# A change to a kernel

A Trainium2 kernel in raw Bass. Each change is traced through the code before it is run; then its result is given, and at the end why.

## The inputs

From the reference program:

~~~python
kernel_name = 'mk_vit_tower_d1_tok_img512_r4_1c4fde'
~~~

The reference program's inputs, by name, type and shape:

~~~text
x: float32 [8, 512, 64, 2]
L0_tok_w1: float32 [64, 8]
L0_tok_w2: float32 [64, 8]
L0_tok_w3: float32 [64, 64]
L0_tok_w4: float32 [64, 8]
L0_tok_w5: float32 [64, 8]
L0_tok_w6: float32 [64, 64]
L0_tok_w7: float32 [64, 8]
L0_tok_w8: float32 [64, 8]
L0_tok_w9: float32 [64, 64]
L0_tok_w10: float32 [64, 8]
L0_tok_w11: float32 [64, 8]
L0_tok_w12: float32 [64, 64]
L0_tok_alpha: float32 [1]
L0_tok_gamma: float32 [1]
L0_attn_norm_g: float32 [128]
L0_attn_norm_b: float32 [128]
L0_attn_W_in: float32 [256, 128]
L0_attn_W_res: float32 [256, 256]
L0_attn_A: float32 [256]
L0_attn_W_B: float32 [256, 128]
L0_attn_w_delta: float32 [128]
L0_attn_b_delta: float32 []
L0_attn_ro_g: float32 [256]
L0_attn_ro_b: float32 [256]
L0_attn_W_ro: float32 [128, 256]
L0_attn_b_ro: float32 [128]
L0_attn_W_gate: float32 [128, 128]
L0_attn_b_gate: float32 [128]
L0_ffn_Wa: float32 [3, 160, 160]
L0_ffn_ba: float32 [3, 160]
L0_ffn_Ws: float32 [3, 160, 160]
L0_ffn_bs: float32 [3, 160]
~~~

## The kernel

This version passes the check below. Parts that the changes do not touch are left out, as marked.

~~~python
from contextlib import ExitStack
import numpy as np
import concourse.bass as bass
from concourse import mybir
F32 = mybir.dt.float32
F16 = mybir.dt.float16
BF16 = mybir.dt.bfloat16
I32 = mybir.dt.int32
ALU = mybir.AluOpType
ACT = mybir.ActivationFunctionType
AX_X = mybir.AxisListType.X
B, L, C = 8, 512, 64
D = C // 8
P = 128
NA = 4
NQ = L // P
NT = NQ * B
H = 256
NH = H // P
# ... lines 20 to 22 left out
AHEAD = 9
ROW = P // NA
STACK = 3
PV = C + 2
# ... lines 27 to 31 left out
MATS = COLS_AT + 3 * NH + 3
# ... lines 33 to 41 left out
def build(nc, x, w_wall, w_mats, w_rows, out):
    ctx = ExitStack()
    with ctx:
        def sb(name, shape, dt=F32):
            return ctx.enter_context(nc.sbuf_tensor(name, shape, dt))
        def sem(name):
            return ctx.enter_context(nc.semaphore(name))
# ... lines 49 to 53 left out
        mats = sb("mats", [P, MATS])
        res_raw = mats[:, 0:NH * H]
        in_raw = mats[:, 512:768]
        b_raw = mats[:, 768:1024]
        ro_raw = mats[:, 1024:1280].rearrange("p (m k) -> p m k", m=NH)
        gate_t = mats[:, GATE_AT:GATE_AT + P + 1]
        a_cols, ro_g_cols, ro_b_cols = (mats[:, COLS_AT + n * NH:COLS_AT + n * NH + NH] for n in range(3))
        cols = mats[:, COLS_AT + 3 * NH:COLS_AT + 3 * NH + 3]
# ... lines 62 to 73 left out
        b_t = sb("b_t", [P, H])
# ... lines 75 to 83 left out
        SSM_LEN = NH * (NQ + 1) * B * P
        keep = sb("keep", [P, SSM_LEN + 2 * P])
        values = keep[:, 0:B * NQ * NA * VW // 2].bitcast(F16).rearrange("p (n a w) -> p n a w", a=NA, w=VW)
        q_stack = keep[:, B * NQ * NA * VW // 2:B * NQ * NA * VW // 2 + B * L // 2].bitcast(F16).rearrange("p (b l) -> p b l", b=B)
# ... lines 88 to 118 left out
        x_hat = sb("x_hat", [P, P])
        x_hat_t = sb("x_hat_t", [P, P])
        gate_pre = sb("gate_pre", [P, P])
        h_all = sb("h_all", [P, NT, P])
        gate_all = sb("gate_all", [P, NT, P])
# ... lines 124 to 131 stand in the diff
        kp_hi = kp[:, :].bitcast(BF16).rearrange("p (m b two) -> p m b two", m=NH, two=2)[:, :, :, 1]
        kp_lo = sb("kp_lo", [P, NH * B], F16)
        carry_id = sb("carry_id", [P, P], F16)
        carry_id_top = sb("carry_id_top", [P, P], BF16)
        keep_row = sb("keep_row", [P, P])
        delta = sb("delta", [P, NT])
        sp_tmp = sb("sp_tmp", [P, 3, NT])
# ... lines 139 to 146 left out
        ssm = keep[:, 0:SSM_LEN].rearrange("p (m q n) -> p m q n", m=NH, q=NQ + 1)
# ... lines 148 to 152 left out
        PS = ctx.enter_context(nc.psum_tensor("PS", [P, 8, 512], F32))
        PRE = [PS[:, i, :].rearrange("p (r m t b) -> p r m t b", r=REGIONS, m=NH, b=B) for i in range(2)]
        X = [PS[:, 2 + a, :] for a in range(NA)]
        TURNED16 = X[0].bitcast(F16)[:, 0:P]
        OUT = PS[:, 6, 0:NA * PV].rearrange("p (a w) -> p a w", a=NA)
# ... lines 158 to 163 stand in the diff
        x_loaded = [sem(f"x_loaded_{b}") for b in range(B)]
        const_ready = sem("const_ready")
        ballast_ready = sem("ballast_ready")
        bounds_turned = sem("bounds_turned")
        bounds_spread = sem("bounds_spread")
# ... lines 169 to 178 left out
        b_t_ready = sem("b_t_ready")
# ... lines 180 to 215 left out
        xn_ready = sem("xn_ready")
        gated = sem("gated")
        gate_raw = sem("gate_raw")
        gate_ready = sem("gate_ready")
# ... lines 220 to 226 left out
        sigma_ready = sem("sigma_ready")
        sigma_half = sem("sigma_half")
        sp_step = sem("sp_step")
        sp_ready = sem("sp_ready")
        k_cols_free = sem("k_cols_free")
# ... lines 232 to 238 stand in the diff
        r_mean_ready = sem("r_mean_ready")
        r_squared = sem("r_squared")
        r_var_ready = sem("r_var_ready")
        r_dev_ready = sem("r_dev_ready")
        readout_scaled = sem("readout_scaled")
# ... lines 244 to 262 left out
        FREE, TWO_FREE, FOUR_FREE, EIGHT_FREE, ROWS_FREE = 1, 2, 4, 8, NH * B
# ... lines 264 to 267 left out
        def tiles_at(work, p, newest):
            for lag in range(3):
                j = newest - lag
                if 0 <= j < NT:
                    work(p + STEPS * lag, j)
        def of_a(p, first, step):
            a = (p - first) // step
            return a if 0 <= a < NA and p == first + a * step else None
# ... lines 276 to 279 left out
        def over_border(j):
            return j >= AHEAD and (j - AHEAD) % REGIONS == REGIONS - 1
        def half_q(c):
            return c // 2
        FIRST_DECAY = NT - AHEAD + 1
        FIRST_READ = FIRST_DECAY + 1
        LAGS = 5
        IN_SCAN = (BODIES - FIRST_READ) * 4
        FULL = NT - B
        SPLIT = NT - B + B // 2
# ... lines 290 to 295 stand in the diff
        def gate_of(j):
            return gate_all[:, j, :] if j < FULL else gate_last[:, j - FULL, :]
        sums_last = [one[:, FULL:NT, :] for one in (h_all, gate_all)]
        def last_quarter(j):
            pair, late = (j - FULL) % (B // 2), (j - FULL) // (B // 2)
            return pair * 2 * P + late * P
        def fed_for(j):
            return (j // 4 if j < FULL else 2 * (NQ - 1) + (j - FULL) // 2 if j < SPLIT else 2 * NQ - 1) * 8 + 8
        def body_readouts(readout, t, i):
            n = (i - FIRST_READ) * 4 + t // 4
            active = range(LAGS) if not isinstance(i, int) else range(min(LAGS, n + 1))
            readout(t % 4, n, (t // 4) % 2, active)
        def rest_of_readouts(readout):
            for n in range(IN_SCAN, NT + LAGS - 1):
                for u in range(4):
                    readout(u, n, n % 2, range(max(0, n - NT + 1), LAGS), alone=True)
# ... lines 312 to 317 left out
        block = ctx.enter_context(nc.Block())
        @block.sync
        def _(sp):
            sp.dma_start(wall[:, :], w_wall).then_inc(wall_loaded, 16)
            for b in range(B):
# ... lines 323 to 328 stand in the diff
                    sp.dma_start(h_last[rows_to, half * B // 2:half * B // 2 + B // 2, :],
                                 h_all[rows_from, FULL + side:NT:2, :]).then_inc(halves_moved, 16)
            sp.wait_ge(gate_scaled, NT)
            for half in range(2):
                for side in range(2):
                    rows_to, rows_from = (slice(n * HALF, n * HALF + HALF) for n in (side, half))
                    sp.dma_start(gate_last[rows_to, half * B // 2:half * B // 2 + B // 2, :],
                                 gate_all[rows_from, FULL + side:NT:2, :]).then_inc(halves_moved, 16)
            for j in range(0, FULL):
                sp.wait_ge(r_out, j + 1)
                sp.dma_start(out_v[:, tile_q(j):tile_q(j) + 1, j % B:j % B + 1, :], gate_all[:, j:j + 1, :]).then_inc(out_done, 16)
            for j in range(FULL, NT):
                sp.wait_ge(r_out, j + 1)
                pair = (j - FULL) % (B // 2)
                first = L - P + (j - FULL) // (B // 2) * HALF
                for side in range(2):
                    sp.dma_start(out[2 * pair + side, first:first + HALF, :], gate_last[side * HALF:side * HALF + HALF, j - FULL, :]
                                 ).then_inc(out_done, 16)
            sp.wait_ge(out_done, 16 * (NT + B))
        @block.gpsimd
        def _(pool):
            g = nc.gpsimd
            for one in start_free:
                pool.sem_inc(one, FREE)
            for two in start_two_free:
                pool.sem_inc(two, TWO_FREE)
            for eight in (read_piece, ssm_done):
                pool.sem_inc(eight, EIGHT_FREE)
# ... lines 357 to 371 left out
            g.memset(xn[:, :, 0:1], 0.0)
# ... lines 373 to 377 left out
            def root(first, last, n):
                pool.wait_ge(sc_step, n)
                g.tensor_tensor(s_two[:, first:last], s_col[:, first:last], minus_half[:, :].to_broadcast([P, last - first]), ALU.pow
# ... lines 381 to 390 left out
            def gate_scale(j):
                pool.wait_ge(norm_ready, j + 1)
                if j > 1:
                    pool.wait_ge(gate_raw, j - 1)
# ... lines 395 to 397 left out
            def work(p, j):
                i = j + p // STEPS - AHEAD
# ... lines 400 to 405 left out
            def mixes():
                pool.wait_ge(mix_made, 1)
                pool.wait_ge(scaled, 2)
                for b in range(B):
                    last = g.tensor_scalar(mix_s[:, b, :], mix[:, :], inv_s[:, b:b + 1], None, ALU.mult)
                last.then_inc(mix_ready, 1)
# ... lines 412 to 419 left out
            for j in range(AHEAD - 1):
# ... lines 421 to 424 left out
            for i in range(FIRST_DECAY):
                for p in range(STEPS):
                    tiles_at(work, p, i + AHEAD)
            def readout(u, n, e, active, alone=False):
                def blend_ends(j):
# ... lines 430 to 437 left out
                    g.tensor_tensor(now, r_base, r_diff, ALU.add).then_inc(h2_ready, 1)
                if 3 in active and u == 0 and n <= IN_SCAN:
                    blend_ends(n - 3)
                if 1 in active and u == 2:
                    j = n - 1
                    pool.wait_ge(r_squared, 2 * j + 2)
                    g.tensor_tensor(r_var[:, :], r_ss[:, 1 - e, :], r_eps[:, :], ALU.add).then_inc(r_var_ready, 1)
# ... lines 445 to 448 left out
                if 3 in active and u == 2:
# ... lines 450 to 454 left out
                    g.tensor_tensor(ln_small[:, s, 0:1], ln_mv[:, s, 1:2], eps_col[:, :], ALU.add).then_inc(ln_var_ready, 1)
# ... lines 456 to 462 left out
                if 2 in active and u == 3 and not alone:
# ... lines 464 to 470 left out
                    g.tensor_tensor(r_base, r_act[:, e, 1, :], now, ALU.add).then_inc(r_base_ready, 1)
            pool.wait_ge(h_ready, NT)
            pool.wait_ge(gate_scaled, NT)
# ... lines 474 to 481 left out
        def _(act):
            a_ = nc.scalar
            act.dma_start(mats[:, :], w_mats).then_inc(mats_loaded, 16)
            act.dma_start(rows[:, :], w_rows.to_broadcast([P, ROWS])).then_inc(rows_loaded, 16)
            act.preload_act_table(ACT.Exp)
            def square(b):
                act.wait_ge(x_loaded[b], 16)
                a_.activation(h_all[:, b * NQ:b * NQ + NQ, :].rearrange("p n c -> p (n c)"), x_t[:, b, :], ACT.Square, accum_out=energy[:, b:b + 1]).then_inc(squared, 1)
            def evacuate(b, k):
# ... lines 491 to 493 left out
                if k < 2:
                    if b > 0:
                        act.wait_ge(stacked, n - 3)
                    a_.activation(rounded[:, k, :], PS[:, n % 2, :], ACT.Identity, scale=sign_s[:, k, b:b + 1],
                                  bias=k_bias[:, b:b + 1] if k else 0.0).then_inc(rounded_ready, 1)
                else:
                    if n == 2:
                        act.wait_ge(const_ready, 3)
                    v1 = values[:, b * NQ + 2 * (k - 2):b * NQ + 2 * (k - 2) + 2, :, 0:C].rearrange("p n a c -> p (n a) c")
                    a_.activation(v1, PS[:, n % 2, :].rearrange("p (a c) -> p a c", c=C), ACT.Identity, scale=s_col[:, b:b + 1]
# ... lines 504 to 508 left out
            def weights_of(j, a):
# ... lines 510 to 513 left out
                a_.activation(prob[:, a, :], X[a], ACT.Exp, scale=e_of[j % B])
            def high_part(j, a):
                if j > 0:
                    act.wait_ge(pv_done, (j - 1) * NA + a + 1)
                a_.activation(prob_hi[:, a, :], X[a], ACT.Exp, scale=e_of[j % B]).then_inc(prob_ready, 1)
            def heads(j):
                act.wait_ge(coef_ready, j + 1)
                for k in range(2):
                    last = a_.activation(o_mul[:, k, :], OUT[:, 2 * k, 0:C], ACT.Copy, scale=coef[:, 2 * k:2 * k + 1])
                last.then_inc(o_ready, 1)
            def hat_taken(j):
# ... lines 525 to 528 left out
                a_.activation(x_hat_t[:, :], MISC[:, 0:P], ACT.Copy).then_inc(hat_copied, 1)
                a_.activation(xn[:, b, 1 + q * P:1 + q * P + P], MISC[:, 0:P], ACT.Identity, scale=cols[:, 0:1], bias=cols[:, 1:2]
                              ).then_inc(xn_ready, 1)
            def gate_tanh(j):
                act.wait_ge(gate_raw, j + 1)
                a_.activation(gate_all[:, j, :], gate_pre[:, :], ACT.Tanh, scale=0.5).then_inc(gate_ready, 1)
            def gate_half(j):
                act.wait_ge(gate_ready, j + 1)
                a_.activation(gate_all[:, j, :], gate_all[:, j, :], ACT.Identity, scale=0.5, bias=half_col[:, :]).then_inc(gate_scaled, 1)
            def work(p, j):
                a = of_a(p, 8, 2)
                if a is not None:
                    weights_of(j, a)
                a = of_a(p, 9, 2)
                if a is not None:
# ... lines 544 to 546 left out
                if p == (30 if j == NT - 1 else hat_slot(33, j)) and j >= AHEAD - 1:
                    gate_tanh(j)
                if p == (31 if j == NT - 1 else hat_slot(36, j)) and j >= AHEAD - 1:
                    gate_half(j)
            def scan(t, i, r):
                act.wait_ge(pre_ready, i * STEPS + (t + 1))
                pre = PRE[t % 2][:, r, :, t // 2, :]
                a_.activation(y16[:, :].rearrange("p (m b) -> p m b", m=NH), pre, ACT.Tanh, scale=back).then_inc(y16_ready, 1)
                a_.activation(ys[:, :, bass.ds(i * STEPS + (1 + t), 1)].rearrange("p (m b) o -> p m (b o)", m=NH), pre,
                              ACT.Tanh, scale=back).then_inc(acted, 1)
                a_.activation(kp[:, :].rearrange("p (m b) -> p m b", m=NH), pre, ACT.Copy, scale=keep_scale
# ... lines 558 to 567 left out
            for j in range(AHEAD - 1):
# ... lines 569 to 594 left out
            for p in range(8, STEPS):
                work(p, AHEAD - 1)
                if p == 13:
                    gate_tanh(AHEAD - 2)
            act.wait_ge(wt_ready, 2)
            back = act.alloc_register("back")
# ... lines 601 to 611 stand in the diff
                    tiles_at(work, t, i + AHEAD)
            def decay(n):
                c, m = n // 2, n % 2
                act.wait_ge(spread, 4 * c + 4)
                a_.activation(ssm[:, m, 1 + c // 2, (c % 2) * 4 * P:(c % 2) * 4 * P + 4 * P], PS[:, 2 + c % 4, :], ACT.Exp,
                              scale=a_cols[:, m:m + 1]).then_inc(decayed, 1)
            def readout(u, n, e, active, alone=False):
                def norm(j, s):
# ... lines 620 to 622 left out
                    a_.activation(gate_of(j),
                                  h_of(j), ACT.Identity,
                                  scale=ln_small[:, s, 0:1], bias=ln_small[:, s, 2:3]).then_inc(r_out, 1)
                def gelu(j):
                    act.wait_ge(readout_scaled, j + 1 + TWO_FREE)
                    act.wait_ge(h2_ready, j - 1 + TWO_FREE)
                    a_.activation(r_act[:, e, :, :], r_pre[:, e, :, :], ACT.Gelu).then_inc(r_gelu, 1)
                def mean_of(j, r, e):
                    act.wait_ge(read_piece, j * 4 + 2 * r + 2 + EIGHT_FREE)
                    a_.activation(r_mean[:, e, r:r + 1], PS[:, read_banks(j, e) + r, 3 * P:3 * P + 1], ACT.Copy).then_inc(r_mean_ready, 1)
                def spread_of(j, r, e):
# ... lines 634 to 636 left out
                    pairs = PS[:, read_banks(j, e) + r, 0:NH * P].rearrange("p (m n) -> p m n", m=NH)
                    a_.activation(r_sq, pairs, ACT.Square, bias=r_mean[:, e, r:r + 1], accum_out=r_ss[:, e, r:r + 1]
# ... lines 639 to 647 left out
                    mean_of(n, 0, e)
                if 4 in active and u == 3:
                    norm(n - 4, e)
            act.wait_ge(sp_step, 4)
            a_.activation(sp_tmp[:, 0, FULL:NT], sp_tmp[:, 0, FULL:NT], ACT.Exp, scale=-1.0).then_inc(sp_ready, 1)
# ... lines 653 to 658 stand in the diff
            for i in range(FIRST_READ, BODIES):
                for t in range(STEPS):
                    scan(t, i, i % REGIONS)
                    if i == FIRST_READ and t < 2:
                        decay(STEPS - 2 + t)
                    if i == FIRST_READ and t == 2:
# ... lines 665 to 668 left out
        def _(dve):
# ... lines 670 to 675 left out
            def patterns():
# ... lines 677 to 679 left out
                for k, (row, size) in enumerate(((STACK + 2 * D, D), (STACK + D, D), (0, STACK - 1), (STACK - 1, 1))):
                    v.reduce_sum(picked[:, k, :], at[:, :, row:row + size], AX_X)
                seq(v.tensor_scalar(picks[:, 0, 0, 0:1], ident[:, 0:1], 1.0, None, ALU.mult))
                seq(v.reduce_sum(pat[:, :], picked[:, :, :], AX_X))
                v.tensor_scalar(sign[:, :], pat[:, 0:2], 2.0, -1.0, ALU.mult, ALU.add)
# ... lines 685 to 694 left out
            def squared_scales(first, last, group):
                dve.wait_ge(energy_summed, group + 1)
                v.tensor_scalar(s_col[:, first:last], MISC[:, first:last], col_max[:, :], 4.0, ALU.mult, ALU.max).then_inc(sc_step, 1)
            def scales(first, last, group):
                size = last - first
                at = slice(first, last)
# ... lines 701 to 710 left out
                v.scalar_tensor_tensor(k_bias[:, at], up[:, at], -1.0, shift_pat[:, :].to_broadcast([P, size]), ALU.mult, ALU.add)
                v.scalar_tensor_tensor(e_col[:, at], inv_s[:, at], float(D) ** -0.5, inv_s[:, at], ALU.mult, ALU.mult
                                       ).then_inc(scaled, 1)
            def stack(b, k):
                n_ = b * 4 + k
                dve.wait_ge(rounded_ready, n_ + 1)
                if k < 2:
                    out_, exact = (q_stack, k_stack)[k][:, b, :], pick_s[:, k, b:b + 1]
                    v.scalar_tensor_tensor(out_, PS[:, n_ % 2, :], exact, rounded[:, k, :], ALU.mult, ALU.subtract).then_inc(stacked, 1)
                else:
                    vals = values[:, b * NQ + 2 * (k - 2):b * NQ + 2 * (k - 2) + 2, :, :].rearrange("p n a w -> p (n a) w")
                    v.scalar_tensor_tensor(vals[:, :, PV:VW], PS[:, n_ % 2, :].rearrange("p (a c) -> p a c", c=C), s_col[:, b:b + 1],
# ... lines 723 to 726 left out
            def row_bounds():
# ... lines 728 to 731 left out
                v.scalar_tensor_tensor(setup[:, 18:19], setup[:, 20:21], NORM_MAX, setup[:, 21:22], ALU.mult, ALU.add
# ... lines 733 to 738 left out
            def input_rows(t, i):
                if (t, i) == (9, 0):
                    v.tensor_scalar(inv_a[:, :], a_row, 1e-8, None, ALU.add).then_inc(inv_a_step, 1)
# ... lines 742 to 746 left out
                if (t, i) == (6, 3):
                    dve.wait_ge(inv_a_step, 5)
                    v.scalar_tensor_tensor(b_t[:, :], b_raw, -1.0, inv_a[:, :], ALU.mult, ALU.mult).then_inc(b_t_ready, 1)
            def readout_gains():
                for m in range(NH):
                    last = v.tensor_scalar(ro_s[:, m, :], ro_raw[:, m, :], ro_g_cols[:, m:m + 1], float(H) ** 0.5, ALU.mult, ALU.mult)
                last.then_inc(ro_scaled, 1)
# ... lines 754 to 759 left out
            def take_bounds():
                dve.wait_ge(bounds_spread, 1)
                dve.wait_ge(rows_loaded, 16)
                v.tensor_tensor(setup[:, 12:13], SPREAD[:, 3:4], b_delta_col, ALU.add)
# ... lines 764 to 794 left out
            def readout_weights():
# ... lines 796 to 800 left out
                v.tensor_tensor(ro_row[:, :], PS[:, 0, P:2 * P], b_ro_row, ALU.add).then_inc(wt_ready, 1)
# ... lines 802 to 824 left out
            def queries(j):
                b, q = j % B, j // B
                dve.wait_ge(shift_turned, j + 1)
                v.tensor_tensor(q_tile[:, :], TURNED16, q_stack[:, b, q * P:q * P + P], ALU.add).then_inc(q_ready, 1)
# ... lines 829 to 832 left out
            def head_sums(j):
                dve.wait_ge(o_ready, j + 1)
                for k in range(2):
                    last = v.scalar_tensor_tensor(h_all[:, j, k * C:k * C + C], OUT[:, 2 * k + 1, 0:C], coef[:, 2 * k + 1:2 * k + 2],
                                                  o_mul[:, k, :], ALU.mult, ALU.add)
                last.then_inc(h_ready, 1)
            def moments(j):
# ... lines 840 to 848 left out
                v.tensor_scalar(small[:, sl, 1:2], mean_var[:, sl, 1:2], EPS, None, ALU.add).then_inc(stat_ready, 1)
# ... lines 850 to 856 left out
            def hat_copy(j):
# ... lines 858 to 860 left out
                v.tensor_copy(x_hat_t[:, :], MISC[:, 0:P]).then_inc(hat_copied, 1)
            def normed(j):
                b, q = j % B, j // B
                v.tensor_scalar(xn[:, b, 1 + q * P:1 + q * P + P], MISC[:, 0:P], cols[:, 0:1], cols[:, 1:2], ALU.mult, ALU.add).then_inc(xn_ready, 1)
            def difference(j):
                b, q = j % B, j // B
                now, last = (xn[:, b, 1 + q * P - back:1 + q * P - back + P] for back in range(2))
                dst = xd[:, :].rearrange("p (q t b) -> p q t b", q=2, b=B)
                dve.wait_ge(xn_ready, j + 1)
                v.scalar_tensor_tensor(dst[:, q % 2, :, b], last, -KEEP, now, ALU.mult, ALU.add).then_inc(xd_ready, 1)
            def gate_in(j):
# ... lines 872 to 876 left out
                v.scalar_tensor_tensor(gate_pre[:, :], MISC[:, 0:P], small[:, j % 2, 4:5], b_gate_row, ALU.mult, ALU.add
                                       ).then_inc(gate_raw, 1)
# ... lines 879 to 918 left out
            def softplus_step(k, cols, step, exp_ready):
# ... lines 920 to 924 left out
                if k == 0:
                    one = v.tensor_scalar(z, z, setup[:, 12:13], None, ALU.add)
                elif k == 1:
                    one = v.tensor_scalar(square, z, -1.0, None, ALU.mult)
                elif k == 2:
                    one = v.tensor_scalar(delta[:, cols], z, 0.0, None, ALU.max)
                elif k == 3:
                    one = v.tensor_tensor(small_exp, z, square, ALU.max)
                elif k == 4:
                    one = v.tensor_scalar(square, small_exp, 2.0, None, ALU.add)
                elif k == 5:
                    one = v.reciprocal(square, square)
                elif k == 6:
                    one = v.tensor_tensor(ratio, small_exp, square, ALU.mult)
                elif k == 7:
                    one = v.tensor_tensor(square, ratio, ratio, ALU.mult)
                elif k == 8:
                    one = v.tensor_scalar(series, square, 1.0 / 15, None, ALU.mult)
                elif k < 15:
                    one = v.scalar_tensor_tensor(series, series, 1.0 / (2 * (15 - k) + 1), square, ALU.add, ALU.mult)
                elif k == 15:
                    one = v.scalar_tensor_tensor(series, series, 1.0, ratio, ALU.add, ALU.mult)
                else:
                    one = v.scalar_tensor_tensor(delta[:, cols], series, 2.0, delta[:, cols], ALU.mult, ALU.add)
                one.then_inc(step, 1)
            def softplus_first(t, i):
# ... lines 951 to 953 left out
                if (t, i) == (5, 16):
                    dve.wait_ge(gate_raw, FULL)
# ... lines 956 to 959 left out
            def softplus(t, i):
# ... lines 961 to 963 left out
                if (t, i) == (14, FIRST_DECAY - 1):
                    dve.wait_ge(gate_raw, NT)
# ... lines 966 to 972 left out
            def sigma_row(m, j, at, size, done):
                col = tile_q(j) * P + at
                row = ys[:, bass.ds(m * B + j % B, 1), bass.ds(col + 1, size)].rearrange("p o n -> p (o n)")
                v.tensor_tensor_scan(row, keep_row[:, 0:size], row, ys[:, bass.ds(m * B + j % B, 1), bass.ds(col, 1)]
                                     .rearrange("p o n -> p (o n)"), ALU.mult, ALU.add).then_inc(done, 1)
# ... lines 978 to 1005 left out
            def last_sums(n, at, size, done):
# ... lines 1007 to 1009 left out
                first = raw[:, 0:1] if at == 0 else dst[:, (at - 1) // HALF, (at - 1) % HALF:(at - 1) % HALF + 1]
                v.tensor_tensor_scan(dst[:, at // HALF, at % HALF:at % HALF + size], keep_row[:, 0:size], raw[:, 1 + at:1 + at + size], first,
                                     ALU.mult, ALU.add).then_inc(done, 1)
            def half(n):
                dve.wait_ge(sigma_ready, (FULL - B + n // NH) * NH + NH + ROWS_FREE)
                last_sums(n, 0, HALF, sigma_half)
            def third(n):
                dve.wait_ge(sigma_half, n + 1)
                last_sums(n, HALF, THIRD, sigma_third)
# ... lines 1019 to 1040 left out
            for j in range(AHEAD - 1):
# ... lines 1042 to 1083 left out
            hat(AHEAD - 2)
            hat_copy(AHEAD - 2)
            normed(AHEAD - 2)
            difference(AHEAD - 2)
            readout_weights()
            gate_in(AHEAD - 2)
            for a in range(NA - 1):
                low_part(AHEAD - 1, a)
            for i in range(FIRST_DECAY):
                for t in range(STEPS):
# ... lines 1094 to 1096 left out
                    tiles_at(work, t, i + AHEAD)
# ... lines 1098 to 1102 left out
            def scale_reads(j, r, e):
                dve.wait_ge(r_dev_ready, j + 1 + FREE)
                dve.wait_ge(r_gelu, j - 1 + TWO_FREE)
                return v.scalar_tensor_tensor(r_pre[:, e, r, :], PS[:, read_banks(j, e) + r, 2 * P:3 * P],
                                              r_dev[:, e, r:r + 1], ro_row[:, :], ALU.mult, ALU.add)
            def ssm_row(s, c):
                if half_q(c) == NQ - 1:
                    row = c % 2 * 4 + s % 4
# ... lines 1111 to 1116 stand in the diff
                elif not (isinstance(c, int) and c == 0):
# ... lines 1118 to 1125 stand in the diff
            def recur(s, c):
                m, k = s // 4, s % 4
                n = c * 8 + s
# ... lines 1129 to 1143 stand in the diff
                dve.wait_ge(h2_ready, j + TWO_FREE)
                v.tensor_tensor(r_diff, r_act[:, e, 0, :], r_act[:, e, 1, :], ALU.subtract).then_inc(r_diff_ready, 1)
                v.tensor_tensor(r_base, r_act[:, e, 1, :], now, ALU.add).then_inc(r_base_ready, 1)
                dve.wait_ge(r_diff_ready, j + 1)
                dve.wait_ge(gate_scaled, NT)
# ... lines 1149 to 1152 left out
                v.tensor_tensor(now, r_base, r_diff, ALU.add).then_inc(h2_ready, 1)
            def readout(u, n, e, active, alone=False):
                if 0 in active and alone and u < 2:
                    for row in range(2):
                        n_row = (n - SPLIT) * 4 + u * 2 + row
                        dve.wait_ge(sigma_third, n_row + 1)
                        last_sums(n_row, HALF + THIRD, THIRD, sigma_last)
# ... lines 1160 to 1176 left out
            dve.wait_ge(pv_done, NA * NT)
            v.memset(ssm[:, :, 0, :].rearrange("p m (b n) -> p m b n", b=B)[:, :, :, P - 1:P], 0.0).then_inc(ssm_zeroed, 1)
            dve.wait_ge(ssm_zeroed, 1)
            for t in range(STEPS):
                scan(t, FIRST_DECAY, FIRST_DECAY % REGIONS)
                sigma(t, FIRST_DECAY)
                softplus(t, FIRST_DECAY)
                if t >= 4:
                    dve.wait_ge(decayed, 2 if t < 8 else 4)
                    feed((t - 4) % 8, (t - 4) // 8)
            for i in range(FIRST_READ, BODIES):
                for t in range(STEPS):
                    scan(t, i, i % REGIONS)
                    sigma(t, i)
                    if i == FIRST_READ and t == 3:
                        dve.wait_ge(decayed, 2 * 2 * NQ)
                    n = (i - FIRST_READ) * 4 + t // 4
                    if t % 4 == 0 and n > 1:
                        scale_reads(n - 2, 1, n % 2).then_inc(readout_scaled, 1)
                    f = FED_EARLY + (i - FIRST_READ) * 8 + t // 2
                    if t % 2 == 0 and f <= 8 * 2 * NQ:
                        recur((f - 1) % 8, (f - 1) // 8)
                    elif t % 2 == 1 and f < 8 * 2 * NQ:
# ... lines 1200 to 1203 left out
        def _(pe):
            t_ = nc.tensor
            def project(b, k):
                n = b * 4 + k
                bank = PS[:, n % 2, :]
# ... lines 1209 to 1212 left out
                if k < 2:
                    t_.matmul(bank, wall[:, k * P:k * P + P], x_t[:, b, :], start=True, stop=True).then_inc(projected, 1)
                else:
                    for one in range(2):
                        at = (2 * (k - 2) + one) * P
                        last = t_.matmul(bank[:, one * H:one * H + H], x_t[:, b, at:at + P], wall[:, 2 * P:], start=one == 0, stop=True,
                                         skip_group_check=True)
                    last.then_inc(projected, 1)
            def sum_energy(first, last, group):
                pe.wait_ge(squared, last)
                t_.matmul(MISC[:, first:last], ones[:, :], energy[:, first:last], start=True, stop=True).then_inc(energy_summed, 1)
            def sum_readout():
                pe.wait_ge(ro_scaled, 1)
                pe.wait_ge(stacked, 4 * B)
                for m in range(NH):
                    t_.matmul(PS[:, 0, 0:P], ones[:, :], ro_s[:, m, :], start=m == 0, stop=m == 1, skip_group_check=True)
                for m in range(NH):
                    last = t_.matmul(PS[:, 0, P:2 * P], ro_b_cols[:, m:m + 1].to_broadcast([P, P]), ro_raw[:, m, :], start=False, stop=m == 1,
                                     skip_group_check=True)
                last.then_inc(ro_summed, 1)
            def keep_clock(bank, size=512):
                t_.matmul(bank[:, 0:size], ident16[:, :], ballast[:, 0:size], start=True, stop=True, skip_group_check=True)
            def clock_bank(n, times):
                pe.wait_ge(stacked, 4 * B - 1 + n)
                for one in range(times):
                    keep_clock(PS[:, n, :])
            def rows(a):
                return slice(a * ROW, a * ROW + ROW)
            def score(j, a):
# ... lines 1242 to 1246 left out
                t_.matmul(X[a], q_stack[rows(a), b, q * P:q * P + P], k_stack[rows(a), b, :], start=True, stop=True
                          ).then_inc(scored, 1)
            def turn_shift(j):
                pe.wait_ge(shift_ready, j + 1)
                t_.transpose(TURNED16, shift_rows[:, :], ident16[:, :]).then_inc(shift_turned, 1)
            def turn_scores(j):
                b = j % B
                pe.wait_ge(q_ready, j + 1)
                for k in range(NQ):
                    for a in range(NA):
                        last = t_.matmul(X[a][:, k * P:k * P + P], k_stack[rows(a), b, k * P:k * P + P], q_tile[rows(a), :],
                                         start=k == 0, stop=k == NQ - 1, skip_group_check=True)
                last.then_inc(turned_ready, 1)
            def weigh_high(j, a):
# ... lines 1261 to 1266 left out
                for k in range(NQ):
                    lhs, vals = prob_hi[:, a, k * P:k * P + P], values[:, b * NQ + k, a, :]
                    t_.matmul(OUT[:, a, :], lhs, vals[:, 0:PV], start=a == 0 and k == 0, stop=False, skip_group_check=True)
                    t_.matmul(OUT[:, a, 0:C], lhs, vals[:, PV:VW], start=False, stop=False, skip_group_check=True)
            def weigh_low(j, a):
                b = j % B
                pe.wait_ge(prob_lo_ready, j * NA + a + 1)
                for k in range(NQ):
                    last = t_.matmul(OUT[:, a, :], prob_lo[:, a, k * P:k * P + P], values[:, b * NQ + k, a, 0:PV], start=False,
                                     stop=a == NA - 1 and k == NQ - 1, skip_group_check=True)
                last.then_inc(pv_done, 1)
            def turn_hat(j):
                pe.wait_ge(hat_ready, j + 1)
                if j > 0:
                    pe.wait_ge(gate_raw, j)
                t_.transpose(MISC[:, 0:P], x_hat[:, :], ident[:, :]).then_inc(hat_turned, 1)
            def gate(j):
                pe.wait_ge(hat_copied, j + 1)
                pe.wait_ge(xn_ready, j + 1)
                t_.matmul(MISC[:, 0:P + 1], x_hat_t[:, :], gate_t, start=True, stop=True).then_inc(gated, 1)
            def work(p, j):
# ... lines 1288 to 1294 left out
                for a in range(NA):
                    if p == ((12, 14, 18, 18) if over_border(j) else (12, 14, 15, 18) if j < AHEAD else (11, 13, 16, 18))[a]:
# ... lines 1297 to 1304 left out
            def scan(t, i, r):
                n = i * STEPS + (t + 1)
                dst = PRE[t % 2][:, r, :, t // 2, :]
                def spread_out(wts, st):
                    for k in range(NH):
                        for m in range(NH):
                            t_.matmul(dst[:, m, :], wts[:, k, m * P:m * P + P], st[:, k * B:k * B + B], start=False, stop=False,
                                      skip_group_check=True)
                pe.wait_ge(y16_ready, n)
                spread_out(res_hi, y16)
                spread_out(res_lo, y16)
# ... lines 1316 to 1322 stand in the diff
                spread_out(res_hi, y_lo)
                pe.wait_ge(kp_lo_ready, n)
                t_.matmul(dst, carry_id[:, :], kp_lo[:, :].rearrange("p (m b) -> p m b", m=NH), start=False, stop=True,
                          skip_group_check=True).then_inc(pre_ready, 1)
            def fill(m, par, i, r, regions=2):
                src = xd[:, :].rearrange("p (i t two b) -> p i two t b", i=2 * B, two=2, b=B)
                first = i % (2 * B)
                t_.matmul(PRE[par][:, r:r + regions, m, :, :], in_t[:, m * P:m * P + P], src[:, first:first + regions, par, :, :],
                          start=r == 0 and m == 0, stop=True, skip_group_check=True)
# ... lines 1332 to 1343 left out
            def turn_bounds():
                pe.wait_ge(bounds_ready, 1)
                t_.matmul(X[1][0:3, 0:P], setup[:, 16:19], ident[:, :], start=True, stop=True).then_inc(bounds_turned, 1)
            def spread_bounds():
                pe.wait_ge(amax_ready, 1)
                pe.wait_ge(cvec_ready, 1)
                t_.matmul(SPREAD[:, 0:3], ones[0:3, :], bound_diag[0:3, :], start=True, stop=True, skip_group_check=True)
                t_.matmul(SPREAD[:, 3:4], ones[:, :], setup[:, 11:12], start=False, stop=True, skip_group_check=True
# ... lines 1352 to 1359 stand in the diff
                    if early and (t == 3 or not behind):
                        pad(SPARE, 240)
                        pad(SPARE, 220)
                elif t == 1:
                    if early and not behind:
# ... lines 1365 to 1369 left out
                        pad(X[1], 240 if t == 4 and behind else 440)
                        if t == 6 or not fill_at:
                            pad(X[1], 500)
                elif t == 7:
                    if tile:
                        pad(X[1], 150)
# ... lines 1376 to 1381 stand in the diff
                    pe.wait_ge(prob_ready, j * NA + 1)
                    pad(X[0], 440)
                    if t == (11 if border else 12):
                        pad(X[0], 240)
                    if t == 14 and not border:
                        pad(X[0], 440)
                if early and not tile and (4 <= t <= 7 or t >= 11):
                    pe.wait_ge(prob_ready, NT * NA)
# ... lines 1390 to 1396 left out
            t_.matmul(X[0], ones[:, :], wall_sq, start=True, stop=True).then_inc(walls_summed, 1)
# ... lines 1398 to 1414 left out
            for j in range(AHEAD - 1):
                turn_scores(j)
                if j == 0:
                    for n in range(4):
                        keep_clock(MISC, 256)
                    project(1, 0)
                    project(1, 1)
                    for n in range(8):
                        keep_clock(MISC, 256)
                if j + 1 < B:
                    project(j + 1, 2)
                if j == AHEAD - 2:
                    sum_readout()
                if j > 0:
                    pe.wait_ge(gate_raw, j - 1)
                    for n in range(4):
                        keep_clock(MISC, 256)
# ... lines 1432 to 1458 left out
                if j > 0:
                    pe.wait_ge(gate_raw, j)
                    for n in range(2):
                        keep_clock(MISC, 256)
            turn_scores(AHEAD - 1)
            for n in range(4):
                keep_clock(PS[:, 1, :])
            turn_hat(AHEAD - 2)
            for n in range(3):
                keep_clock(PS[:, 1, :])
            weigh_high(AHEAD - 1, 0)
            gate(AHEAD - 2)
            for n in range(4):
                keep_clock(PS[:, 1, :])
            weigh_high(AHEAD - 1, 1)
            for n in range(4):
                keep_clock(PS[:, 1, :])
            weigh_high(AHEAD - 1, 2)
# ... lines 1477 to 1479 left out
            fill(1, 0, 0, 0, 1)
            for i in range(FIRST_DECAY):
                for t in range(STEPS):
                    if t == 15 and i % REGIONS == REGIONS - 1:
                        pe.wait_ge(xd_ready, min(i + AHEAD, NT))
# ... lines 1485 to 1496 stand in the diff
                    pe.wait_ge(decayed, 2 * (c - 4) + 2)
                dst = PS[:, 2 + c % 4, (n % 4) * P:(n % 4) * P + P]
                if n >= FULL:
                    dst = PS[:, 2 + c % 4, :].rearrange("p (k h s n) -> p k h s n", h=2, s=2, n=HALF)[:, n % 4 // 2, :, n % 2, :]
                t_.matmul(dst, delta[:, n:n + 1].to_broadcast([P, P]), ident[:, :],
                          start=True, stop=True).then_inc(spread, 1)
            def read_one(r, m, j, e):
                bank = PS[:, read_banks(j, e) + r, :]
                if j < FULL:
                    src = ys[:, m * B + j % B, 1 + (j // B) * P:1 + (j // B) * P + P] if r == 0 else ssm[:, m, j // B + 1, (j % B) * P:(j % B) * P + P]
                else:
                    at = last_quarter(j)
                    src = sums_last[m][:, j - FULL, :] if r == 0 else ssm[:, m, NQ, at:at + P]
                if m == 0:
                    t_.transpose(bank[:, 0:P], src, ident[:, :])
                one = t_.matmul(bank[:, NH * P:NH * P + P + 1], src, ro_pair[:, m, :], start=m == 0, stop=m == NH - 1, skip_group_check=True)
                if m == 1:
                    one = t_.transpose(bank[:, P:2 * P], src, ident[:, :])
                one.then_inc(read_piece, 1)
            def readout(u, n, e, active, alone=False):
                if 1 in active and u == 0:
                    read_one(1, 1, n - 1, 1 - e)
                if 0 in active and u == 1:
# ... lines 1520 to 1525 left out
                    if alone and n == IN_SCAN:
                        pe.wait_ge(ssm_done, NT * NH + EIGHT_FREE)
# ... lines 1528 to 1531 left out
                    if alone or n < 4 or n >= FULL:
                        keep_clock(PS[:, read_banks(n, e), :])
                    read_one(0, 0, n, e)
                if 0 in active and u == 2:
                    read_one(0, 1, n, e)
                if 0 in active and u == 3:
                    pe.wait_ge(ssm_done, fed_for(n) + EIGHT_FREE)
                    if alone or n < 4 or n >= FULL:
# ... lines 1540 to 1546 stand in the diff
                scan_body(t, FIRST_DECAY, FIRST_DECAY % REGIONS)
                if t == 12:
# ... lines 1549 to 1556 stand in the diff
                    if i == FIRST_READ and t == 0:
                        pe.wait_ge(decayed, 12)
                    if i == FIRST_READ and t == 2:
                        for n in range(2):
# ... lines 1561 to 1569 stand in the diff
    get = lambda name: np.asarray(inputs[name])
    wall = np.zeros((P, 2 * P + NA * C), np.float32)
    for a, (q, k, v) in enumerate(((0, 0, 0), (0, 1, 1), (1, 1, 1), (1, 0, 0))):
        w_q, w_k, w_v = (get(f"L0_tok_w{3 * a + n + 1}") for n in range(3))
        for g in range(3):
# ... lines 1575 to 1582 left out
    mats = np.concatenate([by_rows(attn("W_res").T), attn("W_in").T, attn("W_B").T, by_rows(attn("W_ro").T), attn("W_gate").T,
                           np.zeros((P, 1), np.float32), halves("A"), halves("ro_g"), halves("ro_b"),
# ... lines 1585 to 1587 left out
    assert mats.shape == (P, MATS)
    return {"in_wall": wall, "in_mats": np.ascontiguousarray(mats), "in_rows": rows}
# ... lines 1590 to 1600 left out
~~~

## The check

Each version is built for the chip and then run in the instruction-level simulator with its race detector on. The run must end, and the outputs must be finite and agree with the reference within bounds. A version can fail by a data race, a semaphore race, a deadlock, NaN or inf, wrong values, a read of memory that it has not written, or a refusal by the build. The simulator fills memory that was never written with NaN and refuses most reads of bytes that still belong to an earlier tile.

## Change 1, to the kernel above

~~~diff
--- before.py
+++ after.py
@@ -124,8 +124,10 @@
         xn = sb("xn", [P, B, 1 + L])
         xd = sb("xd", [P, 2 * P * B])
         z_all = sb("z_all", [P, NT])
-        h_last = sb("h_last", [P, B, P])
-        gate_last = sb("gate_last", [P, B, P])
+        last = sb("last", [P, NH, B, P])
+        h_last, gate_last = last[:, 0, :, :], last[:, 1, :, :]
+        drives = sb("drives", [P, NH, 2 * B + B // 2, P])
+        late_drives = mats[:, 0:B * P].rearrange("p (m k n) -> p m k n", m=NH, n=P)
         y16 = sb("y16", [P, NH * B], F16)
         y_lo = sb("y_lo", [P, NH * B], F16)
         kp = sb("kp", [P, NH * B])
@@ -158,6 +160,7 @@
         SPARE = PS[:, 6, NA * PV:512]
         MISC = PS[:, 7, :]
         SPREAD = MISC[:, 288:292]
+        DRIVE = MISC[:, 512 - NH * P:512]
         wall_loaded = sem("wall_loaded")
         mats_loaded = sem("mats_loaded")
         rows_loaded = sem("rows_loaded")
@@ -232,7 +235,8 @@
         spread = sem("spread")
         decayed = sem("decayed")
         ssm_zeroed = sem("ssm_zeroed")
-        ssm_fed = sem("ssm_fed")
+        drive_made = sem("drive_made")
+        drive_taken = sem("drive_taken")
         ssm_scaled = sem("ssm_scaled")
         ssm_done = sem("ssm_done")
         read_piece = sem("read_piece")
@@ -290,6 +294,22 @@
         HALF = P // 2
         THIRD = HALF // 2
         FED_EARLY = STEPS - 4
+        FIRST_DRIVE = 4
+        LATE_DRIVE = FIRST_DRIVE + AHEAD - 2
+        def drives_of(j):
+            q, b = j // B, j % B
+            if q == 0:
+                return last[:, :, b, :]
+            if j < NT - B // 2:
+                return drives[:, :, j - B, :]
+            return late_drives[:, :, b - B // 2, :]
+        def drive_count(j):
+            return 2 * j + 2 if j < LATE_DRIVE else 2 * (j - LATE_DRIVE) + 1 if j < 2 * LATE_DRIVE else j + 1
+        def early_drive(i):
+            return i - FIRST_DRIVE if FIRST_DRIVE <= i < FIRST_DRIVE + LATE_DRIVE else None
+        def late_drive(i):
+            j = i + AHEAD - 2
+            return j if LATE_DRIVE <= j < NT - 1 else None
         assert IN_SCAN == SPLIT
         def h_of(j):
             return h_all[:, j, :] if j < FULL else h_last[:, j - FULL, :]
@@ -323,6 +343,7 @@
                 sp.dma_start(x_t[:, b, :], x[:, b, :]).then_inc(x_loaded[b], 16)
             out_v = out.rearrange("b (q p) c -> p q b c", p=P)
             sp.wait_ge(h_ready, NT)
+            sp.wait_ge(ssm_done, B * NH + EIGHT_FREE)
             for half in range(2):
                 for side in range(2):
                     rows_to, rows_from = (slice(n * HALF, n * HALF + HALF) for n in (side, half))
@@ -601,11 +622,18 @@
             act.reg_load(back, setup[0:1, 7:8].bitcast(I32))
             keep_scale = act.alloc_register("keep_scale")
             act.reg_load(keep_scale, setup[0:1, 24:25].bitcast(I32))
+            def take_drive(j):
+                act.wait_ge(drive_made, drive_count(j))
+                a_.activation(drives_of(j), DRIVE.rearrange("p (m n) -> p m n", m=NH), ACT.Copy).then_inc(drive_taken, 1)
             for i in range(FIRST_DECAY):
                 for t in range(STEPS):
                     scan(t, i, i % REGIONS)
                     if t == 5 and i < AHEAD - 1:
                         gate_half(i)
+                    if t == 2 and early_drive(i - 1) is not None:
+                        take_drive(early_drive(i - 1))
+                    if t == 7 and late_drive(i) is not None:
+                        take_drive(late_drive(i))
                     if (t, i) == (7, 17):
                         act.wait_ge(sp_first, 4)
                         a_.activation(sp_tmp[:, 0, 0:FULL], sp_tmp[:, 0, 0:FULL], ACT.Exp, scale=-1.0).then_inc(sp_first_ready, 1)
@@ -653,6 +681,8 @@
             act.wait_ge(pv_done, NA * NT)
             for t in range(STEPS):
                 scan(t, FIRST_DECAY, FIRST_DECAY % REGIONS)
+                if t == 0:
+                    take_drive(NT - 1)
                 if t >= 2:
                     decay(t - 2)
             act.wait_ge(k_cols_free, 1)
@@ -1111,6 +1141,8 @@
                     pairs = ssm[:, s // 4, NQ, :].rearrange("p (k h s n) -> p k h s n", h=2, s=2, n=HALF)
                     return pairs[:, row // 2, :, row % 2, :]
                 return ssm[:, s // 4, half_q(c) + 1, (c % 2) * 4 * P + (s % 4) * P:(c % 2) * 4 * P + (s % 4) * P + P]
+            def drive_row(s, c):
+                return drives_of(half_q(c) * B + c % 2 * 4 + s % 4)[:, s // 4, :]
             def feed(s, c):
                 if s > 0:
                     recur(s - 1, c)
@@ -1118,8 +1150,8 @@
                     recur(7, c - 1)
                 feed_scaled(s, c)
             def feed_scaled(s, c):
-                dve.wait_ge(ssm_fed, c * 8 + s + 1)
-                fed = PS[:, 6 + s % 2, 0:P]
+                dve.wait_ge(drive_taken, drive_count(half_q(c) * B + c % 2 * 4 + s % 4))
+                fed = drive_row(s, c)
                 if half_q(c) == NQ - 1:
                     fed = fed.rearrange("p (h n) -> p h n", h=2)
                 v.scalar_tensor_tensor(fed, ssm_row(s, c), 1.0, fed, ALU.subtract, ALU.mult).then_inc(ssm_scaled, 1)
@@ -1129,15 +1161,16 @@
                 row = ssm_row(s, c)
                 dve.wait_ge(ssm_scaled, n + 1)
                 dve.wait_ge(ssm_done, n - 7 + EIGHT_FREE)
+                fed = drive_row(s, c)
                 first = ssm[:, m, half_q(c), (c % 2) * 4 * P + k * P + P - 1:(c % 2) * 4 * P + k * P + P]
                 if half_q(c) == NQ - 1:
-                    v.tensor_tensor_scan(row[:, 0, :], row[:, 0, :], PS[:, 6 + s % 2, 0:HALF], first, ALU.mult, ALU.add
+                    v.tensor_tensor_scan(row[:, 0, :], row[:, 0, :], fed[:, 0:HALF], first, ALU.mult, ALU.add
                                          ).then_inc(ssm_halved, 1)
                     dve.wait_ge(ssm_halved, n - 8 * 2 * (NQ - 1) + 1)
-                    v.tensor_tensor_scan(row[:, 1, :], row[:, 1, :], PS[:, 6 + s % 2, HALF:P], row[:, 0, HALF - 1:HALF], ALU.mult, ALU.add
+                    v.tensor_tensor_scan(row[:, 1, :], row[:, 1, :], fed[:, HALF:P], row[:, 0, HALF - 1:HALF], ALU.mult, ALU.add
                                          ).then_inc(ssm_done, 1)
                 else:
-                    v.tensor_tensor_scan(row, row, PS[:, 6 + s % 2, 0:P], first, ALU.mult, ALU.add).then_inc(ssm_done, 1)
+                    v.tensor_tensor_scan(row, row, fed, first, ALU.mult, ALU.add).then_inc(ssm_done, 1)
             def blend(j, e):
                 now = h_of(j)
                 dve.wait_ge(r_gelu, j + 1 + TWO_FREE)
@@ -1316,7 +1349,7 @@
                 pe.wait_ge(kp_ready, n)
                 t_.matmul(dst, carry_id_top[:, :], kp_hi, start=False, stop=False,
                           skip_group_check=True)
-                zeros = 112 if i < FIRST_DECAY else 0
+                zeros = 112 if i != FIRST_DECAY else 0
                 if zeros:
                     t_.matmul(PS[:, t % 2, 0:zeros], ident16[:, :], ballast[:, 0:zeros], start=False, stop=False, skip_group_check=True)
                 pe.wait_ge(lo_ready, n)
@@ -1352,8 +1385,28 @@
                           ).then_inc(bounds_spread, 1)
             def pad(at, size):
                 t_.matmul(at[:, 0:size], ident16[:, :], ballast[:, 0:size], start=False, stop=True, skip_group_check=True)
+            def drive(j):
+                b, q = j % B, j // B
+                pe.wait_ge(b_t_ready, 1)
+                if drive_count(j) > 1:
+                    pe.wait_ge(drive_taken, drive_count(j) - 1)
+                pe.wait_ge(xn_ready, j + 1)
+                for m in range(NH):
+                    one = t_.matmul(DRIVE[:, m * P:m * P + P], b_t[:, m * P:m * P + P], xn[:, b, 1 + q * P:1 + q * P + P],
+                                    start=True, stop=True, skip_group_check=True)
+                one.then_inc(drive_made, 1)
             def pads(t, i):
                 j = i + AHEAD
+                if t == 6 and late_drive(i) is not None:
+                    drive(late_drive(i))
+                    return
+                if t == 10 and early_drive(i) is not None:
+                    pe.wait_ge(gate_raw, j - 1)
+                    drive(early_drive(i))
+                    return
+                if t == 14 and j == NT:
+                    drive(NT - 1)
+                    return
                 tile, early, fill_at = j < NT, j <= NT, i % REGIONS < 2 and t in (4, 5, 8, 9)
                 border, behind = i % REGIONS == REGIONS - 1, i % REGIONS == 0
                 if t in (2, 3):
@@ -1376,6 +1429,8 @@
                 elif t in (8, 9, 10):
                     if early:
                         pe.wait_ge(gate_raw, j - 1)
+                        if late_drive(i) is not None:
+                            pe.wait_ge(drive_taken, drive_count(late_drive(i)))
                         for n in range(2 if fill_at else 4):
                             pad(MISC, 245)
                 elif tile and t > 10 and (t < 15 or not border):
@@ -1485,12 +1540,6 @@
                     scan_body(t, i, i % REGIONS)
                     pads(t, i)
                     tiles_at(work, t, i + AHEAD)
-            def feed(s, c):
-                m, k = s // 4, s % 4
-                pe.wait_ge(ssm_done, c * 8 + (s - 1) + EIGHT_FREE)
-                t_.matmul(PS[:, 6 + s % 2, 0:P], b_t[:, m * P:m * P + P],
-                          xn[:, (c % 2) * 4 + k, 1 + half_q(c) * P:1 + half_q(c) * P + P],
-                          start=True, stop=True).then_inc(ssm_fed, 1)
             def spread_delta(n):
                 c = n // 4
                 if c >= 4:
@@ -1540,7 +1589,6 @@
                         keep_clock(PS[:, read_banks(n, e) + 1, :])
                     read_one(1, 0, n, e)
             pe.wait_ge(pv_done, NA * NT)
-            pe.wait_ge(b_t_ready, 1)
             pe.sem_inc(k_cols_free, 1)
             pe.wait_ge(sp_first, 17)
             for t in range(STEPS):
@@ -1549,8 +1597,6 @@
                     pe.wait_ge(sp_step, 17)
                 spread_delta(2 * t)
                 spread_delta(2 * t + 1)
-                if t >= 4:
-                    feed((t - 4) % 8, (t - 4) // 8)
             for i in range(FIRST_READ, BODIES):
                 for t in range(STEPS):
                     scan_body(t, i, i % REGIONS)
@@ -1561,9 +1607,6 @@
                             keep_clock(PS[:, 3, :])
                     if i == FIRST_READ and t == 4:
                         pe.wait_ge(decayed, 2 * 2 * NQ)
-                    f = FED_EARLY + (i - FIRST_READ) * 8 + t // 2
-                    if t % 2 == 0 and f < 8 * 2 * NQ:
-                        feed(f % 8, f // 8)
                     body_readouts(readout, t, i)
             rest_of_readouts(readout)
 def pack(inputs):
~~~

### Trace

1. The diff, hunk by hunk.
 - Buffers: `h_last` and `gate_last` become halves of one `last`. `drives` [P, 2, 20, P] is new. `late_drives` views `mats[:, 0:1024]`.
 - PSUM: `DRIVE` = bank 7, columns 256:512.
 - Semaphores: `ssm_fed` goes; `drive_made` and `drive_taken` come.
 - Helpers: `drives_of`, `drive_count`, `early_drive`, `late_drive`.
 - SP: an added wait `ssm_done, B * NH + EIGHT_FREE`.
 - ACT: `take_drive` at t == 2 (early), t == 7 (late), and body 24 t == 0.
 - DVE: `feed_scaled` and `recur` use SBUF rows instead of banks 6 and 7.
 - PE: `zeros` is also on in bodies 25 onward; `drive` sits in `pads`; pads at t 8 to 10 may wait on `drive_taken`; `feed`, its calls and the late `b_t_ready` wait go.

2. Constants. B = 8, NQ = 4, NT = 32, FIRST_DECAY = 24, FIRST_READ = 25. `IN_SCAN == SPLIT` = 28 gives BODIES = 32, and 512 steps give STEPS = 16. FED_EARLY = 12 and LATE_DRIVE = 11.

3. Counts. For j 0..10 `drive_count` is 2, 4, ..., 22; for 11..21 it is 1, 3, ..., 21; for 22..31 it is 23..32. Each of 1..32 occurs once.
 PE order: body 4 has t 6 j 11 (1) and t 10 j 0 (2). Body 14 has j 21 (21) and j 10 (22). Body 15 has j 22 (23). Body 23 has j 30 (31), then t 14 j 31 (32).
 ACT order: body 4 t 7 (1), body 5 t 2 (2), body 5 t 7 (3), ..., body 15 t 2 (22) and t 7 (23), ..., body 23 t 7 (31), body 24 t 0 (32). The orders match. Each semaphore has one incrementing engine, so no other increment can meet a wait.

4. Can the waits form a cycle? PE `scan(t)` produces `pre_ready` i*16+t+1, which ACT `scan(t)` awaits. PE at t 6 waits for the take at ACT t 2. ACT at t 7 waits for the PE drive at t 6. PE at t 8 waits for that take, which needs only ACT `scan(7)`. The drive at t 10 waits for the same late take. `b_t_ready` comes from DVE at (6, 3), before body 4. At body 24, ACT t 0 needs drive 31, issued in body 23. No cycle.

5. Is `xn` present? A late drive in body i uses tile i+7 and waits `xn_ready` i+8. That tile was at lag 1 in body i-1, whose gate path belongs near its end and at lag 2. `pe.wait_ge(xn_ready, j + 1)` closes the data dependency.

6. Bank 7, bytes. `gate` uses columns 0:129, `pad(MISC, 245)` ends at 245, `keep_clock(MISC, 256)` at 256; DRIVE begins at 256. SPREAD at 288:292 belongs to the setup. `start=True` clears bits, not data, as the Trainium skill's PSUM page says, so the second m and later transposes leave the first drive half intact. No sum is open there.

7. Bank 7, collisions. The same page says different engines must not meet in one bank and quadrant even at other columns.
 Late take, ACT t 7: the next PE write to the bank is pads 8 to 10, held by `pe.wait_ge(drive_taken, ...)`.
 Late drive, PE t 6: could DVE still be reading in `gate_in(i+7)`? PE `scan(6)` waits `y16_ready` from ACT `scan(5)`, which follows `gate_tanh(i+7)` and its wait on `gate_raw` if that slot is 33 (t 1), or anything up to t 4. That closes at slot 33.
 Early drive, t 10: it waits `gate_raw, j - 1` itself. `turn_hat(i+8)` is likely not open yet; its slot is left out.
 Early take, ACT t 2: `gate_tanh` at slot 33 precedes it in ACT order, so gate and `gate_in` are finished; the next PE write is the drive at t 6, which waits for the take. `hat_slot` is left out, so a slot later than 33 for some j cannot be judged.

8. Drive 31, PE body 23 t 14. Does `gate_in(31)` finish first? `drive` waits `drive_taken` 31 and `xn_ready` 32, not `gate_raw` 32. ACT's `gate_tanh(31)` is at p 30, t 14, so PE has no order through it. PE `scan(14)` waits for low parts belonging to the step-13 state, most plausibly from DVE `scan(13)`. A `gate_in(31)` at t 12 or earlier is therefore ordered; one at t 13 may not be. The DVE slot is left out. This is a possible bank conflict, not an established one. The bytes do not overlap.

9. Take 31 at body 24 t 0: ACT has passed `gate_tanh(31)`. The printed body 24 PE code writes scan banks 0 and 1 and spread banks 2 to 5; the pads after t 14 in body 23 wait on `prob_ready`, which guards X, but their targets are left out. Nothing printed meets the take.

10. Destinations. q = 0 goes to `last`, taken in bodies 5 to 12. The halves DMA overwrites it only after `ssm_done` reaches 24, which is 16 recurrences, c = 0 and 1, exactly the q = 0 reads. `recur` f = 16 runs at body 25 t 8. `half` needs the third quarter finished and belongs several bodies later, so the delayed copy is not part of a cycle.
 `drives` takes j 8..27 at indices 0..19, which fits 20.
 `late_drives` takes j 28..31 at 0..3; 2 * 4 * 128 = 1024 columns end exactly at `ro_raw`. They cover `res_raw`, `in_raw` and `b_raw`. The first write is body 21; the last printed read of `b_raw` is DVE (6, 3), ordered through `b_t_ready`, PE and `drive_made`. The derived weights precede the scan through `wt_ready`; `in_t`'s allocation is left out.

11. Feed. For (s, c) = (0, 0), j = 0, m = 0; for (4, 1), j = 4, m = 1; for (7, 7), j = 31, m = 1. The old matmul used batch (c % 2) * 4 + k, quarter half_q(c) and column block m: the same mapping. `feed_scaled` waits `drive_taken`, rewrites the row in place and increments `ssm_scaled`; `recur` waits for n + 1. In the last quarter `fed[:, 0:HALF]` and `fed[:, HALF:P]` match the two halves of the row. The operands start at partition 0 in SBUF, so no quadrant mismatch arises. The previous quarter is held by `ssm_done` n + 1, meaning n - 7 recurrences done.

12. Removed PE waits. `ssm_fed` supplied only the drive. Decay data still has DVE waits: 2, 4, then 16 at body 25 t 3. At t 1 the feed is f = 12, c = 1, s = 4, covered by count 4.

13. `zeros` in bodies 25 to 31 adds the ballast product to columns 0:112 of bank t % 2, the bank that PE `scan(t)` already writes, after `kp_ready`. Bodies 0 to 23 do the same arithmetic, and `keep_clock` still reads ballast in the readouts. The values stay unchanged.

14. Names and space. `last` inside engine functions is local, and `drives_of` closes over the buffer in `build`. Growth is 2 * 20 * 128 * 4 = 20480 bytes per partition; the other two tiles merge without growth. The total cannot be formed since many allocations are left out.

15. Weighing. No certain fault appears. The riskiest accesses are the unguarded bank 7 write of drive 31 at t 14 and the 20 KiB of growth; neither is settled by printed lines. The riskiest new reuse, `last` under the halves DMA, is closed by `sp.wait_ge(ssm_done, B * NH + EIGHT_FREE)`. The forecast is a pass, with a bank conflict as the likeliest alternative.

Verdict before the run: it passes the check (chance of passing: 70 in 100).

### Result

The version failed with a data race.

~~~text
PsumBankConflict: PSUM bank conflict (core 0): DVE READ(PS) and the earlier PE WRITE(PS) both use PSUM bank 7, partitions 0-31, and nothing orders them: the earlier instruction is PE instruction #8871 and engine DVE is only synchronized with PE instructions through #8854.
Prior Instruction I-21224 :  PE Matmult out=[dt.float32@PS_set+3968:[[4096, 128], [1, 128]]] in=[dt.float32@xn_set+3976:[[4104, 128], [1, 128]], dt.float32@b_t_set+128:[[256, 128], [1, 128]]] start_tensor_calc=True stop_tensor_calc=True tile_size=(128, 128) tile_position=(0, 0)  update:S[drive_made]++1
Current Instruction I-8221 : DVE TensorCopy wait:S[gate_ready]>=31 out=[dt.float32@z_all_set+31:[[32, 128], [1, 1]]] in=[dt.float32@PS_set+3712:[[4096, 128], [1, 1]]] 
~~~

## Trying a fix

Step 8 found it. PE #8871 writes offset 3968, bank 7 column 384, from `xn` batch 7, quarter 3: `drive(31)`, m = 1. DVE's copy of column 128 (3712) into `z_all` column 31 belongs to tile 31's gate. Waiting for `gate_raw` 32 supplies the order.

~~~diff
--- before.py
+++ after.py
@@ -1406,4 +1406,5 @@
                     return
                 if t == 14 and j == NT:
+                    pe.wait_ge(gate_raw, NT)
                     drive(NT - 1)
                     return
~~~

The copy likely precedes DVE's `gate_raw` increment, so count 32 puts both gate reads before the drive. PE has already issued that gate by #8854. ACT awaits the same count at t 14 before `scan(15)`, so DVE should reach it without PE's step 15: no cycle is expected. The build fits, and earlier drives raised no conflict. Remaining risks are the later bodies: reuse of `mats`, the halves DMA and the ballast product. Chance of passing: 80 in 100.

The patched version passed the check.

The run confirms that waiting for `gate_raw` 32 orders drive 31 behind tile 31's gate reads, and the check found no second fault in the later bodies; the patched version was not run on a chip. It cures the fault and keeps every drive. That the copy precedes the increment was guessed, since those lines are left out; the run bears it out.

## Why change 1 failed

The rule, from the Trainium skill's PSUM page and the message, is that two engines must be ordered per bank and quadrant even when their columns differ. Before the change nothing printed wrote a drive product to bank 7 until `feed` in body 24, at t 5, steps after the last gate.

On a chip, if the accesses overlap, the page gives PSUM_COLLISION and mostly wrong data for the reader.

The trace in hindsight. Step 8 found the exact pair but left it as "a possible bank conflict, not an established one", and step 15 forecast a pass over it. Its reading that PE `scan(14)` waits for the step-13 state rests partly on left-out DVE lines, but it fits the message: that order could not cover a reader that DVE runs after its `scan(13)`.

The DVE slot of `gate_in(31)` is left out, but the printed waits did not rule out a reader as late as t 14. ACT runs `gate_tanh(31)` at p 30, which is t 14 of body 23, after the `y16_ready` increment that PE needs. DVE's `softplus` waits `gate_raw, NT` at `(14, FIRST_DECAY - 1)`. The early drive carries `pe.wait_ge(gate_raw, j - 1)`, and drive 31 had no counterpart.

The late drives have no direct `gate_raw` wait either. Step 7 ordered them through ACT for a `gate_tanh` slot up to t 4; `hat_slot` is left out, and the patched run reported no conflict there. Step 15's other open risk, the 20 KiB of growth, was harmless: the patched version keeps it and builds.

To carry over. When a change puts a matmul into unused columns of a PSUM bank that another engine still reads or writes in the same quadrant, find for each call site, the last tile's included, the order that covers that access's completion. A site without the wait its sibling carries is unproved until another edge, direct or through a third engine, is found to cover it.
